# A change to a kernel

A Trainium2 kernel in Tile for eight cores. Each change is traced through the code before it is run; then its result is given, and at the end why.

## The inputs

From the reference program:

~~~python
kernel_name = 'mk_adaln_attn_ffn_d1_seqx_r8_8c3dda'
~~~

The reference program's inputs, by name, type and shape, before any split over the cores:

~~~text
x: bfloat16 [8, 256, 128]
cond_8: bfloat16 [8, 8]
L0_cond_skill_gate: bfloat16 [8, 128, 512]
L0_cond_skill_up: bfloat16 [8, 128, 512]
L0_cond_skill_down: bfloat16 [8, 512, 128]
L0_cond_shared_gate: bfloat16 [128, 512]
L0_cond_shared_up: bfloat16 [128, 512]
L0_cond_shared_down: bfloat16 [512, 128]
L0_attn_Wq: bfloat16 [128, 128]
L0_attn_bq: bfloat16 [128]
L0_attn_Wdown: bfloat16 [128, 32]
L0_attn_bdown: bfloat16 [32]
L0_attn_Wup: bfloat16 [32, 256]
L0_attn_bup: bfloat16 [256]
L0_attn_Wout: bfloat16 [128, 128]
L0_attn_bout: bfloat16 [128]
L0_cond2_W_base: bfloat16 [128, 128]
L0_cond2_b_base: bfloat16 [128]
L0_cond2_As: bfloat16 [8, 16, 128]
L0_cond2_Bs: bfloat16 [8, 128, 16]
L0_ffn_switch_w: bfloat16 [128, 8]
L0_ffn_switch_b: bfloat16 [8]
L0_ffn_w1: bfloat16 [8, 128, 512]
L0_ffn_b1: bfloat16 [8, 512]
L0_ffn_w2: bfloat16 [8, 512, 128]
L0_ffn_b2: bfloat16 [8, 128]
~~~

## The kernel

This version passes the check below.

~~~python
import concourse.bass as bass
from concourse import mybir
from concourse.libnrt import PhysicalAddress, get_dma_mask_from_physical, logical_to_physical_core_id
F32 = mybir.dt.float32
BF = mybir.dt.bfloat16
F16 = mybir.dt.float16
I32 = mybir.dt.int32
U32 = mybir.dt.uint32
ACT = mybir.ActivationFunctionType
ALU = mybir.AluOpType
AX = mybir.AxisListType
NH_PE = (8, 0)
NH_POOL = (4, 6)
NEG = -1.0e30
def input_shard_spec():
    b = ("core_a", "core_b", "hbm")
    return {"x": (b, None, None), "cond_8": (b, None)}
def kernel(tc, ins, outs):
    nc = tc.nc
    out = outs[0]
    i = {k.replace("L0_", ""): v for k, v in ins.items()}
    pe, act, dve, pool, sp = nc.tensor, nc.scalar, nc.vector, nc.gpsimd, nc.sync
    with (
        tc.sbuf_pool(name="const", bufs=1) as cp,
        tc.sbuf_pool(name="work", bufs=2) as wp,
        tc.tile_pool(name="dram", bufs=1, space=bass.MemoryType.DRAM) as dp,
        tc.psum_pool(name="pbig", bufs=2) as pb,
        tc.psum_pool(name="pacc", bufs=1) as pa,
    ):
        def big():
            return pb.tile([128, 1024], F32, tag="big", name="big")
        def bank(tag, shape, dt=F32):
            return pa.tile(shape, dt, tag=tag, name="bank" + tag)
        def sb(shape, dt, name):
            return cp.tile(shape, dt, name=name)
        with tc.manual_schedule():
            condb = sb([128, 8], BF, "condb")
            c0row = i["cond_8"][0:1, :]
            sp.dma_start(out=condb[:], in_=c0row.partition_broadcast(128) if hasattr(c0row, "partition_broadcast") else c0row.broadcast(0, 128))
            x = sb([128, 2, 128], BF, "x")
            act.dma_start(out=x[:], in_=i["x"][0].rearrange("(c p) d -> p c d", c=2))
            wg = [sb([128, 512], BF, f"wg{j}") for j in range(3)]
            wu = [sb([128, 512], BF, f"wu{j}") for j in range(3)]
            wd = [sb([128, 4, 128], BF, f"wd{j}") for j in range(3)]
            sp.dma_start(out=wg[0][:], in_=i["cond_shared_gate"][:, :])
            act.dma_start(out=wu[0][:], in_=i["cond_shared_up"][:, :])
            sp.dma_start(out=wd[0][:], in_=i["cond_shared_down"].rearrange("(p c) d -> p c d", c=4))
            wq = sb([128, 128], BF, "wq")
            act.dma_start(out=wq[:], in_=i["attn_Wq"][:, :])
            wqkv = sb([128, 384], F32, "wqkv")
            act.preload_act_table(ACT.Gelu_apprx_tanh)
            ident = sb([128, 128], BF, "ident")
            pool.memset(ident[:], 0.0)
            pool.affine_select(out=ident[:], in_=ident[:], compare_op=ALU.not_equal, fill=1.0, base=0, pattern=[[-1, 128]], channel_multiplier=1)
            wdown = sb([128, 32], BF, "wdown")
            pool.dma_start(out=wdown[:], in_=i["attn_Wdown"][:, :])
            wup = sb([32, 256], BF, "wup")
            pool.dma_start(out=wup[:], in_=i["attn_Wup"][:, :])
            bdown = sb([32, 1], BF, "bdown")
            pool.dma_start(out=bdown[:], in_=i["attn_bdown"].rearrange("(p o) -> p o", o=1))
            bup = sb([1, 256], BF, "bup")
            pool.dma_start(out=bup[:], in_=i["attn_bup"].rearrange("(o p) -> o p", o=1))
            def warm(n, tag, cols=512):
                z = bank(tag, [128, 512])
                for _ in range(n):
                    pe.matmul(z[:, 0:cols], lhsT=zero[:, 0:128], rhs=zero[:, 0:cols], start=True, stop=True)
            zero = sb([128, 512], BF, "zero")
            dve.memset(zero[:].bitcast(U32), 0)
            identf = sb([128, 128], F32, "identf")
            ident16 = sb([128, 128], F16, "ident16")
            ones = sb([1, 128], BF, "ones")
            dve.memset(ones[:], 1.0)
            tiny = sb([128, 1], F32, "tiny")
            dve.memset(tiny[:], 1e-30)
            sel = sb([128, 128], BF, "sel")
            dve.memset(sel[:].bitcast(U32), 0)
            dve.memset(sel[0:1, :], 1.0)
            dve.memset(sel[32:33, :], 1.0)
            bqkv = sb([128, 384], BF, "bqkv")
            dve.memset(bqkv[:].bitcast(U32), 0)
            boutp = sb([128, 128], BF, "boutp")
            dve.memset(boutp[:].bitcast(U32), 0)
            b2p = sb([128, 128], BF, "b2p")
            dve.memset(b2p[:].bitcast(U32), 0)
            wdf = [None, sb([128, 4, 128], F32, "wdf1"), sb([128, 4, 128], F32, "wdf2")]
            mpad = []
            for c in range(2):
                m = sb([128, 128], BF, f"mpad{c}")
                dve.memset(m[:].bitcast(U32), 0)
                dve.memset(m[:, 8:9], 1.0)
                mpad.append(m)
            rr_ = {}
            condf = sb([128, 8], F32, "condf")
            dve.tensor_copy(condf[:], condb[:])
            cmax = sb([128, 8], F32, "cmax")
            cidx = sb([128, 8], U32, "cidx")
            dve.max_with_indices(out_max=cmax[:], out_indices=cidx[:], in_=condf[:])
            for j in (1, 2):
                for eng, dst, src in ((sp, wg[j], "cond_skill_gate"), (act, wu[j], "cond_skill_up")):
                    r = eng.value_load(cidx[0:1, j - 1:j], min_val=0, max_val=7)
                    eng.dma_start(out=dst[:], in_=i[src][bass.ds(r, 1), :, :].rearrange("e d f -> (e d) f"))
                    rr_[eng is act, j] = r
            for j in (1, 2):
                sp.dma_start(out=wd[j][:], in_=i["cond_skill_down"][bass.ds(rr_[False, j], 1), :, :].rearrange("e (p c) d -> (e p) c d", c=4))
            wdif = sb([128, 1], F32, "wdif")
            dve.tensor_sub(wdif[:], cmax[:, 0:1], cmax[:, 1:2])
            wth = sb([128, 1], F32, "wth")
            act.activation(wth[:], wdif[:], ACT.Tanh, scale=0.5)
            wgt = [None, sb([128, 1], F32, "w0"), sb([128, 1], F32, "w1_")]
            warm(6, "C")
            xT_ps = bank("D", [128, 256], BF)
            for c in range(2):
                pe.transpose(xT_ps[:, c * 128:(c + 1) * 128], x[:, c, :], ident[:])
            xT = sb([128, 256], BF, "xT")
            dve.tensor_copy(xT[:], xT_ps[:])
            warm(4, "C", 128)
            xTf = sb([128, 256], F32, "xTf")
            dve.tensor_scalar(wgt[1][:], wth[:], 0.5, 0.5, ALU.mult, ALU.add)
            dve.tensor_scalar(wgt[2][:], wth[:], -0.5, 0.5, ALU.mult, ALU.add)
            bs = sb([128, 8, 16], BF, "bs")
            sp.dma_start(out=bs[:], in_=i["cond2_Bs"].rearrange("e o r -> o e r"))
            wl = sb([128, 1], BF, "wl")
            sp.dma_start(out=wl[:], in_=bass.AP(c0row.tensor, 0, [[1, 8], [0, 16], [1, 1]]))
            wout = sb([128, 128], BF, "wout")
            sp.dma_start(out=wout[:], in_=i["attn_Wout"][:, :])
            as_ = sb([128, 128], BF, "as_")
            sp.dma_start(out=as_[:], in_=i["cond2_As"].rearrange("e r c -> (e r) c"))
            wbase = sb([128, 128], BF, "wbase")
            sp.dma_start(out=wbase[:], in_=i["cond2_W_base"][:, :])
            sp.dma_start(out=bqkv[0:1, 0:128], in_=i["attn_bq"].rearrange("(o p) -> o p", o=1))
            boutc = sb([128, 1], BF, "boutc")
            sp.dma_start(out=boutc[:], in_=i["attn_bout"].rearrange("(p o) -> p o", o=1))
            bbase = sb([128, 1], BF, "bbase")
            sp.dma_start(out=bbase[:], in_=i["cond2_b_base"].rearrange("(p o) -> p o", o=1))
            sww = sb([128, 8], BF, "sww")
            sp.dma_start(out=sww[:], in_=i["ffn_switch_w"][:, :])
            swb = sb([1, 8], BF, "swb")
            sp.dma_start(out=swb[:], in_=i["ffn_switch_b"].rearrange("(o p) -> o p", o=1))
            w1 = sb([128, 8, 512], BF, "w1")
            w1v = i["ffn_w1"].rearrange("e d f -> d e f")
            w2 = sb([128, 8, 4, 128], BF, "w2")
            w2v = i["ffn_w2"].rearrange("e (p c) d -> p e c d", c=4)
            sp.dma_start(out=w1[:], in_=w1v)
            sp.dma_start(out=w2[:], in_=w2v)
            sp.dma_start(out=boutp[0:1, :], in_=i["attn_bout"].rearrange("(o p) -> o p", o=1))
            sp.dma_start(out=b2p[0:8, :], in_=i["ffn_b2"][:, :])
            pool.tensor_copy(wqkv[:, 0:128], wq[:])
            pool.tensor_copy(identf[:], ident[:])
            pool.tensor_copy(ident16[:], ident[:])
            asf = sb([128, 128], F32, "asf")
            woutf = sb([128, 128], F32, "woutf")
            boutf = sb([128, 1], F32, "boutf")
            swwf = sb([128, 8], F32, "swwf")
            bbf = sb([128, 1], F32, "bbf")
            wl2 = sb([128, 1], F32, "wl2")
            def widen(step):
                if step < 3:
                    pool.tensor_copy(wdf[step][:], wd[step][:])
                else:
                    pool.tensor_scalar(wl2[:], wl[:], 2.0, None, ALU.mult)
                    for dst, src in ((asf, as_), (woutf, wout), (boutf, boutc), (swwf, sww), (bbf, bbase)):
                        pool.tensor_copy(dst[:], src[:])
            iota8 = sb([128, 8], F32, "iota8")
            selm = sb([128, 8, 2], BF, "selm")
            baug = sb([128, 8, 512], BF, "baug")
            def shut():
                pool.iota(iota8[:], pattern=[[1, 8]], base=0, channel_multiplier=0, allow_small_or_imprecise_dtypes=True)
                pool.memset(selm[:], 0.0)
                pool.memset(selm[0:8], NEG)
                pool.affine_select(out=selm[0:8], in_=selm[0:8], compare_op=ALU.not_equal, fill=0.0, base=0, pattern=[[-1, 8], [0, 2]], channel_multiplier=1)
                pool.tensor_copy(baug[:].bitcast(F32), selm[:].bitcast(F32).broadcast_to([128, 8, 256]))
                sp.dma_start(out=baug[8:9], in_=i["ffn_b1"].rearrange("(o e) f -> o e f", o=1))
            cT = [None, None]
            cn = [0, 0]
            parts = {}
            def up(j, c):
                cs = slice(c * 128, (c + 1) * 128)
                if (j, c) == (1, 1):
                    g, u = bank("C", [128, 512])[:], bank("D", [128, 512])[:]
                else:
                    gu = big()
                    g, u = gu[:, 0:512], gu[:, 512:1024]
                for f in range(4):
                    pe.matmul(g[:, f * 128:(f + 1) * 128], lhsT=wg[j][:, f::4], rhs=xT[:, cs], start=True, stop=True)
                for f in range(4):
                    pe.matmul(u[:, f * 128:(f + 1) * 128], lhsT=wu[j][:, f::4], rhs=xT[:, cs], start=True, stop=True)
                ge = wp.tile([128, 512], F32, name="ge", bufs=3)
                act.activation(ge[:], g, ACT.Gelu_apprx_tanh)
                parts[j, c] = ge, u
            def hid(j, c):
                ge, u = parts[j, c]
                h = wp.tile([128, 512], F32, name="h", bufs=3)
                if j == 0:
                    dve.tensor_mul(h[:], ge[:], u)
                else:
                    dve.scalar_tensor_tensor(h[:], ge[:], wgt[j][:], u, ALU.mult, ALU.mult)
                parts[j, c] = h
            def hi(j, c, eng):
                h = parts[j, c]
                hh = wp.tile([128, 512], BF, name="hh", bufs=3)
                hl = wp.tile([128, 512], BF, name="hl", bufs=3)
                parts[j, c] = h, hh, hl
                if eng is act:
                    act.copy(hh[:], h[:])
                else:
                    eng.tensor_copy(hh[:], h[:])
            def lo(j, c, eng):
                h, hh, hl = parts[j, c]
                eng.tensor_sub(hl[:], h[:], hh[:])
                parts[j, c] = hh, hl
            def down(j, c):
                if cT[c] is None:
                    cT[c] = bank("AB"[c], [128, 128])
                w, hs = (wdf[j], (parts[j, c],)) if j and c == 0 else (wd[j], parts[j, c])
                for part in hs:
                    for f in range(4):
                        pe.matmul(cT[c][:], lhsT=w[:, f, :], rhs=part[:, f * 128:(f + 1) * 128], start=(cn[c] == 0), stop=(cn[c] == (15, 23)[c]))
                        cn[c] += 1
            kview = "p (g d) -> p g d"
            vview = "p (d g) -> p g d"
            def four(t):
                return t.rearrange("p (g two d) -> p g two d", two=2, d=8)
            wdT = sb([32, 128], BF, "wdT")
            fa = {}
            def fold_a(step):
                halves = ((0, kview), (1, vview))
                if step == 0:
                    wdT_ps = bank("C", [32, 128], BF)
                    pe.transpose(wdT_ps[:], wdown[:], ident[:])
                    dve.tensor_copy(wdT[:], wdT_ps[:])
                elif step == 5:
                    bkv_ps = bank("B", [64, 256])
                    pe.matmul(bkv_ps[:], lhsT=bdown[:].broadcast_to([32, 64]), rhs=wup[:], start=True, stop=False)
                    pe.matmul(bkv_ps[:], lhsT=ones[:, 0:64], rhs=bup[:], start=False, stop=True)
                    fa["bkv"] = four(bkv_ps[:])
                    fa["bkv32"] = four(bkv_ps[32:33, :])
                elif step == 1:
                    for s, rr in halves:
                        act.copy(bqkv[0:64, 128 + 128 * s:256 + 128 * s].rearrange(rr, d=8), fa["bkv"][:, :, s, :])
                elif step == 2:
                    for s, rr in halves:
                        lo32 = bqkv[32:33, 128 + 128 * s:256 + 128 * s].rearrange(rr, d=8)
                        dve.tensor_sub(lo32, fa["bkv32"][:, :, s, :], lo32)
                elif step == 3:
                    wkv_ps = bank("C", [128, 256])
                    pe.matmul(wkv_ps[:], lhsT=wdT[:], rhs=wup[:], start=True, stop=True)
                    fa["wkv"] = four(wkv_ps[:])
                    for s, rr in halves:
                        act.copy(wqkv[:, 128 + 128 * s:256 + 128 * s].rearrange(rr, d=8), fa["wkv"][:, :, s, :])
            fw = {}
            bsf = sb([128, 128], F32, "bsf")
            woTf = sb([128, 128], F32, "woTf")
            wef = sb([128, 128], F32, "wef")
            wof = sb([128, 128], F32, "wof")
            mf = sb([128, 128], F32, "mf")
            wsf = sb([128, 8], F32, "wsf")
            msf = sb([128, 8], F32, "msf")
            def fold(step):
                if step == 0:
                    bsT_ps = bank("C", [128, 128], BF)
                    pe.transpose(bsT_ps[:], bs[:].rearrange("p e r -> p (e r)"), ident[:])
                    act.activation(bsf[:], bsT_ps[:], ACT.Copy, scale=wl2[:])
                    act.activation(xTf[:], xT[:], ACT.Identity, bias=boutf[:])
                elif step == 1:
                    woT_ps = bank("D", [128, 128], BF)
                    pe.transpose(woT_ps[:], wout[:], ident[:])
                    act.copy(woTf[:], woT_ps[:])
                elif step == 2:
                    we_ps = bank("C", [128, 128])
                    pe.matmul(we_ps[:], lhsT=wbase[:], rhs=ident[:], start=True, stop=False)
                    pe.matmul(we_ps[:], lhsT=asf[:], rhs=bsf[:], start=False, stop=True)
                    wo_ps = bank("D", [128, 128])
                    pe.matmul(wo_ps[:], lhsT=ident[:], rhs=wbase[:], start=True, stop=False)
                    pe.matmul(wo_ps[:], lhsT=bsf[:], rhs=asf[:], start=False, stop=True)
                    fw["e"] = we_ps, wo_ps
                elif step == 3:
                    act.copy(wef[:], fw["e"][0][:])
                    act.copy(wof[:], fw["e"][1][:])
                elif step == 4:
                    ws_ps = bank("D", [128, 8])
                    pe.matmul(ws_ps[:, 0:8], lhsT=wof[:], rhs=swwf[:], start=True, stop=True)
                    m_ps = bank("C", [128, 128])
                    pe.matmul(m_ps[:], lhsT=woTf[:], rhs=wef[:], start=True, stop=True)
                    fw["m"] = ws_ps, m_ps
                elif step == 5:
                    ws_ps, m_ps = fw["m"]
                    act.copy(wsf[:], ws_ps[:, 0:8])
                    act.copy(mf[:], m_ps[:])
                elif step == 6:
                    ms_ps = bank("D", [128, 8])
                    pe.matmul(ms_ps[:], lhsT=woTf[:], rhs=wsf[:], start=True, stop=True)
                    fw["ms"] = ms_ps
                else:
                    act.copy(msf[:], fw["ms"][:])
            st = {}
            def qkv(c, step):
                if step == 0:
                    if c == 0:
                        q_ps = bank("C", [128, 256])
                        v_ps = bank("D", [128, 128])
                    else:
                        b = big()
                        q_ps, v_ps = b[:, 0:256], b[:, 512:640]
                    pe.matmul(q_ps[:], lhsT=sel[:], rhs=bqkv[:, 0:256], start=True, stop=False)
                    pe.matmul(v_ps[:], lhsT=sel[:], rhs=bqkv[:, 256:384], start=True, stop=False)
                    st.setdefault(c, {}).update(q_ps=q_ps, v_ps=v_ps)
                elif step == 1:
                    cf = wp.tile([128, 128], F32, name="cf")
                    act.copy(cf[:], cT[c][:])
                    st.setdefault(c, {})["cf"] = cf
                elif step == 2:
                    cf = st[c]["cf"]
                    pe.matmul(st[c]["q_ps"][:], lhsT=cf[:], rhs=wqkv[:, 0:256], start=False, stop=True)
                    pe.matmul(st[c]["v_ps"][:], lhsT=cf[:], rhs=wqkv[:, 256:384], start=False, stop=True)
                else:
                    qk = wp.tile([128, 256], F32, name="qk")
                    act.copy(qk[:], st[c]["q_ps"][:])
                    st[c]["qk"] = qk
            def vsum(c):
                v_ps = st[c]["v_ps"][:]
                vj = wp.tile([128, 128], BF, name="vj")
                vm = wp.tile([128, 1], F32, name="vm")
                act.activation(vj[:], v_ps, ACT.Abs, bias=tiny[:], accum_out=vm[:])
                st[c]["vm"] = vm
            def vscale(c):
                vs = wp.tile([128, 1], F32, name="vs")
                vi = wp.tile([128, 1], F32, name="vi")
                dve.tensor_scalar(vs[:].bitcast(I32), st[c]["vm"][:].bitcast(I32), 0x7F800000, None, ALU.bitwise_and)
                dg = wp.tile([128, 128], BF, name="dg")
                act.activation(dg[:], ident[:], ACT.Copy, scale=vs[:])
                st[c].update(vs=vs, vi=vi, dg=dg)
            def vscale2(c):
                dve.reciprocal(st[c]["vi"][:], st[c]["vs"][:])
                vv = wp.tile([128, 128], F16, name="vv")
                act.activation(vv[:], st[c]["v_ps"][:], ACT.Copy, scale=st[c]["vi"][:])
                st[c]["vv"] = vv
            hv = [16 - n for n in NH_POOL]
            npe = NH_PE
            def prods(c):
                def views(t):
                    return (t[:, 0:128].rearrange("p (h d) -> p h d", d=8).unsqueeze(3).broadcast_to([128, 16, 8, 16]),
                            t[:, 128:256].rearrange("p (g d) -> p d g", d=8).unsqueeze(1).broadcast_to([128, 16, 8, 16]))
                q4, k4 = views(st[c]["qk"])
                pr = wp.tile([128, 16, 8, 16], F32, name="pr")
                S = wp.tile([128, 16, 16], F32, name="S")
                st[c].update(pr=pr, S=S, q4=q4, k4=k4)
            def score_mul(c, a, b, d0=0, d1=8):
                q4, k4 = st[c]["q4"], st[c]["k4"]
                dve.tensor_mul(st[c]["pr"][:, a:b, d0:d1], q4[:, a:b, d0:d1], k4[:, a:b, d0:d1])
            def score_red(c, a, b):
                dve.tensor_reduce(st[c]["S"][:, a:b], st[c]["pr"][:, a:b].rearrange("p h d g -> p h g d"), AX.X, ALU.add)
            def score_pe(c, d0, d1):
                n = npe[c]
                if d0 == 0:
                    st[c]["S_ps"] = bank("AB"[c], [128, 272])
                o = st[c]["S_ps"][:, 0:n * 16].rearrange("p (h g) -> p h g", g=16)
                for d in range(d0, d1):
                    pe.matmul(o, lhsT=identf[:], rhs=st[c]["pr"][:, 0:n, d, :], start=(d == 0), stop=(d == 7))
            def score_pool(c):
                pr, S, q4, k4 = (st[c][n] for n in ("pr", "S", "q4", "k4"))
                a = hv[c]
                pool.tensor_mul(pr[:, a:], q4[:, a:], k4[:, a:])
                pool.tensor_add(pr[:, a:, 0:4], pr[:, a:, 0:4], pr[:, a:, 4:8])
                pool.tensor_add(pr[:, a:, 0:2], pr[:, a:, 0:2], pr[:, a:, 2:4])
                pool.tensor_add(S[:, a:], pr[:, a:, 0], pr[:, a:, 1])
            def smax(c, step):
                S, n = st[c]["S"], npe[c]
                if n:
                    sp_ = st[c]["S_ps"][:, 0:n * 16].rearrange("p (h g) -> p h g", g=16)
                if step == 0:
                    mx = wp.tile([128, 16], F32, name="mx")
                    st[c]["mx"] = mx
                    if n:
                        dve.tensor_reduce(mx[:, 0:n], sp_, AX.X, ALU.max)
                    dve.tensor_reduce(mx[:, n:], S[:, n:], AX.X, ALU.max)
                else:
                    mx = st[c]["mx"]
                    if n:
                        dve.tensor_sub(S[:, 0:n], sp_, mx[:, 0:n].unsqueeze(2).broadcast_to([128, n, 16]))
                    dve.tensor_sub(S[:, n:], S[:, n:], mx[:, n:].unsqueeze(2).broadcast_to([128, 16 - n, 16]))
                    P = wp.tile([128, 16, 16], F16, name="P")
                    st[c]["P"] = P
                    act.activation(P[:], S[:], ACT.Exp, scale=float(1.0 / 8.0 ** 0.5))
            def psum_(c):
                if not npe[c]:
                    st[c]["S_ps"] = bank("AB"[c], [128, 272])
                sm = st[c]["S_ps"][:, 256:272]
                for g in range(16):
                    pe.matmul(sm, lhsT=ident16[:], rhs=st[c]["P"][:, :, g], start=(g == 0), stop=(g == 15))
            def weigh(c, step):
                P = st[c]["P"]
                if step == 0:
                    rs = wp.tile([128, 16], F16, name="rs")
                    with nc.allow_low_precision(reason="softmax weights are used in fp16"):
                        dve.reciprocal(rs[:], st[c]["S_ps"][:, 256:272])
                    st[c]["rs"] = rs
                elif step == 1:
                    Pn = wp.tile([128, 16, 16], F16, name="Pn")
                    dve.tensor_mul(Pn[:], P[:], st[c]["rs"][:].unsqueeze(2).broadcast_to([128, 16, 16]))
                    pv = wp.tile([128, 16, 8, 16], F16, name="pv")
                    st[c].update(Pn=Pn, pv=pv)
                else:
                    P4 = st[c]["Pn"][:].unsqueeze(2).broadcast_to([128, 16, 8, 16])
                    v4 = st[c]["vv"][:].rearrange("p (d g) -> p d g", d=8).unsqueeze(1).broadcast_to([128, 16, 8, 16])
                    dve.tensor_mul(st[c]["pv"][:], P4, v4)
            def oT(c):
                pv, dg = st[c]["pv"], st[c]["dg"]
                o_ps = bank("AB"[c], [128, 128])
                for g in range(16):
                    pe.matmul(o_ps[:], lhsT=pv[:].rearrange("p h d g -> p (h d) g")[:, :, g], rhs=dg[:], start=(g == 0), stop=(g == 15))
                of = wp.tile([128, 128], F32, name="of")
                act.copy(of[:], o_ps[:])
                st[c]["of"] = of
            def cond2(c, step):
                cs = slice(c * 128, (c + 1) * 128)
                if step == 0:
                    lg_ps = bank("BD"[c], [128, 8])
                    pe.matmul(lg_ps[:], lhsT=bbase[:].broadcast_to([128, 128]), rhs=sww[:], start=True, stop=False)
                    pe.matmul(lg_ps[:], lhsT=ones[:], rhs=swb[:], start=False, stop=False)
                    pe.matmul(lg_ps[:], lhsT=xTf[:, cs], rhs=wsf[:], start=False, stop=False)
                    tT_ps = bank("C", [128, 128])
                    pe.matmul(tT_ps[:], lhsT=wef[:], rhs=xTf[:, cs], start=True, stop=False)
                    st[c].update(lg_ps=lg_ps, tT_ps=tT_ps)
                else:
                    of, lg_ps, tT_ps = (st[c][n] for n in ("of", "lg_ps", "tT_ps"))
                    pe.matmul(lg_ps[:], lhsT=of[:], rhs=msf[:], start=False, stop=True)
                    pe.matmul(tT_ps[:], lhsT=mf[:], rhs=of[:], start=False, stop=True)
                    tT = wp.tile([128, 128], BF, name="tT")
                    act.activation(tT[:], tT_ps[:], ACT.Identity, bias=bbf[:])
                    st[c]["tT"] = tT
            lg = sb([128, 2, 8], F32, "lg")
            lmax = sb([128, 2, 8], F32, "lmax")
            lidx = sb([128, 2, 8], U32, "lidx")
            def route(c, step):
                lg_ps = st[c]["lg_ps"]
                if step == 0:
                    dve.max(lmax[:, c, :], lg_ps[:])
                elif step == 1:
                    dve.max_index(lidx[:, c, :], lmax[:, c, :], lg_ps[:])
                elif step == 2:
                    act.copy(lg[:, c, :], lg_ps[:])
                elif step == 3:
                    dve.tensor_tensor(mpad[c][:, 0:8], iota8[:], lidx[:, c, 0:1].broadcast_to([128, 8]), ALU.is_equal)
                    mT_ps = bank("D", [128, 128])
                    st[c]["mT_ps"] = mT_ps
                elif step == 4:
                    pe.matmul(st[c]["mT_ps"][:], lhsT=mpad[c][:], rhs=ident[:], start=True, stop=True)
                else:
                    mT = wp.tile([128, 128], BF, name="mT")
                    if c == 0:
                        act.copy(mT[:], st[c]["mT_ps"][:])
                    else:
                        dve.tensor_copy(mT[:], st[c]["mT_ps"][:])
                    st[c]["mT"] = mT
            def resid(c):
                xb = bank("C", [128, 128])
                pe.matmul(xb[:], lhsT=ident[:], rhs=x[:, c, :], start=True, stop=False)
                pe.matmul(xb[:], lhsT=sel[:], rhs=boutp[:], start=False, stop=False)
                pe.matmul(xb[:], lhsT=st[c]["of"][:], rhs=woutf[:], start=False, stop=True)
                xs = sb([128, 128], F32, f"xs{c}")
                dve.tensor_copy(xs[:], xb[:])
                y = bank("AB"[c], [128, 128])
                pe.matmul(y[:], lhsT=st[c]["mT"][:], rhs=b2p[:], start=True, stop=False)
                st[c].update(xs=xs, y=y)
            def ffn_z(c, e2):
                tT = st[c]["tT"]
                z = big()
                for e in (2 * e2, 2 * e2 + 1):
                    for f in range(4):
                        o = (e - 2 * e2) * 512 + f * 128
                        pe.matmul(z[:, o:o + 128], lhsT=w1[:, e, f::4], rhs=tT[:], start=(f == 0), stop=False, skip_group_check=True)
                st[c, e2, "z"] = z
            def ffn_g(c, e2):
                z, mT = st[c, e2, "z"], st[c]["mT"]
                for e in (2 * e2, 2 * e2 + 1):
                    for f in range(4):
                        o = (e - 2 * e2) * 512 + f * 128
                        pe.matmul(z[:, o:o + 128], lhsT=baug[:, e, f::4], rhs=mT[:], start=False, stop=True, skip_group_check=True)
                hf = wp.tile([128, 1024], BF, name="hf", bufs=3)
                act.activation(hf[:], z[:], ACT.Gelu_apprx_tanh)
                st[c, e2] = hf
            def ffn_y(c, e2):
                hf, y = st[c, e2], st[c]["y"]
                for e in (2 * e2, 2 * e2 + 1):
                    for f in range(4):
                        o = (e - 2 * e2) * 512 + f * 128
                        pe.matmul(y[:], lhsT=hf[:, o:o + 128], rhs=w2[:, e, f, :], start=False, stop=(e == 7 and f == 3))
            fin = [sb([128, 128], BF, "fin0"), sb([128, 128], BF, "fin1")]
            up(0, 0)
            fold_a(0)
            up(0, 1)
            hid(0, 0)
            fold_a(5)
            fold_a(3)
            hi(0, 0, act)
            hid(0, 1)
            hi(0, 1, pool)
            lo(0, 0, dve)
            up(1, 0)
            up(2, 0)
            hid(1, 0)
            hid(2, 0)
            fold_a(1)
            fold_a(2)
            down(0, 0)
            up(1, 1)
            widen(1)
            up(2, 1)
            hid(1, 1)
            down(1, 0)
            widen(2)
            lo(0, 1, pool)
            hid(2, 1)
            hi(1, 1, act)
            hi(2, 1, act)
            down(2, 0)
            qkv(0, 0)
            qkv(0, 1)
            down(0, 1)
            widen(3)
            lo(1, 1, dve)
            lo(2, 1, dve)
            shut()
            qkv(0, 2)
            qkv(0, 3)
            prods(0)
            score_pool(0)
            vsum(0)
            down(1, 1)
            fold(0)
            score_mul(0, 0, 8, 0, 2)
            score_mul(0, 0, 8, 2, 5)
            score_pe(0, 0, 2)
            vscale(0)
            vscale2(0)
            score_mul(0, 0, 8, 5, 8)
            score_pe(0, 2, 5)
            act.preload_act_table(ACT.Exp)
            score_mul(0, 8, hv[0])
            score_pe(0, 5, 8)
            score_red(0, 8, hv[0])
            fold(1)
            down(2, 1)
            fold(2)
            qkv(1, 1)
            smax(0, 0)
            smax(0, 1)
            qkv(1, 0)
            fold(3)
            psum_(0)
            qkv(1, 2)
            fold(4)
            qkv(1, 3)
            prods(1)
            score_pool(1)
            fold(5)
            weigh(0, 0)
            weigh(0, 1)
            weigh(0, 2)
            fold(6)
            fold(7)
            vsum(1)
            oT(0)
            vscale(1)
            vscale2(1)
            score_mul(1, 0, 5)
            score_red(1, 0, 5)
            cond2(0, 0)
            cond2(0, 1)
            score_mul(1, 5, 10)
            for k in range(5):
                route(0, k)
            ffn_z(0, 0)
            route(0, 5)
            score_red(1, 5, 10)
            smax(1, 0)
            smax(1, 1)
            act.preload_act_table(ACT.Gelu_apprx_tanh)
            ffn_g(0, 0)
            ffn_z(0, 1)
            ffn_g(0, 1)
            psum_(1)
            weigh(1, 0)
            weigh(1, 1)
            weigh(1, 2)
            resid(0)
            ffn_y(0, 0)
            ffn_z(0, 2)
            ffn_g(0, 2)
            cond2(1, 0)
            oT(1)
            ffn_y(0, 1)
            cond2(1, 1)
            for k in range(3):
                route(1, k)
            ffn_z(0, 3)
            ffn_g(0, 3)
            for k in range(3, 6):
                route(1, k)
            ffn_y(0, 2)
            ffn_z(1, 0)
            ffn_g(1, 0)
            ffn_y(0, 3)
            resid(1)
            ffn_z(1, 1)
            ffn_g(1, 1)
            lz = sb([128, 2, 8], F32, "lz")
            dve.tensor_sub(lz[:], lg[:], lmax[:, :, 0:1].broadcast_to([128, 2, 8]))
            th = sb([128, 2, 8], F32, "th")
            act.activation(th[:], lz[:], ACT.Tanh, scale=0.5)
            den = sb([128, 2, 8], F32, "den")
            dve.tensor_scalar(den[:], th[:], -1.0, 1.0, ALU.mult, ALU.add)
            dve.reciprocal(den[:], den[:])
            dve.scalar_tensor_tensor(den[:], th[:], 1.0, den[:], ALU.add, ALU.mult)
            prob = sb([128, 2], F32, "prob")
            dve.tensor_reduce(prob[:], den[:], AX.X, ALU.add)
            dve.reciprocal(prob[:], prob[:])
            def final(c):
                dve.scalar_tensor_tensor(fin[c][:], st[c]["y"][:], prob[:, c:c + 1], st[c]["xs"][:], ALU.mult, ALU.add)
            ffn_y(1, 0)
            final(0)
            ffn_z(1, 2)
            ffn_g(1, 2)
            ffn_y(1, 1)
            ffn_z(1, 3)
            ffn_g(1, 3)
            ffn_y(1, 2)
            ffn_y(1, 3)
            final(1)
        land = dp.tile([2, 8, 128, 128], BF, name="land", addr_space="Local")
        with tc.collective(replica_groups=[list(range(8))], shared_outs=[land[:]], sems=2) as cc:
            for arm in tc.SwitchCoreId([mybir.EngineType.Pool, mybir.EngineType.SP], n=256):
                rank = arm.logical % 8
                here = int(arm) % 128
                def phys(r):
                    return logical_to_physical_core_id(arm.logical - rank + r, arm.node_id_4)
                root = PhysicalAddress.from_phys(phys(0), node_id=arm.node_id_4)
                for c in range(2):
                    cc.remote_dma(land[c, rank], fin[c][:], remote_sem=cc.sems[c], pid=root.pnc, routing_id=root.rid, dma_engine_mask=get_dma_mask_from_physical(here, phys(0)))
                if rank == 0:
                    total = sum(bin(get_dma_mask_from_physical(phys(r), phys(0))).count("1") for r in range(8))
                    for c in range(2):
                        cc.wait_inc(cc.sems[c], total, acquire=[land[c]])
                        nc.sync.dma_start(out=out.rearrange("b (c p) d -> c b p d", c=2)[c], in_=land[c])
~~~

## The check

Each version is built for the chip and then run in the instruction-level simulator with its race detector on. The run must end, and the outputs must be finite and agree with the reference within bounds. A version can fail by a data race, a semaphore race, a deadlock, NaN or inf, wrong values, a read of memory that it has not written, or a refusal by the build. The simulator fills memory that was never written with NaN and refuses most reads of bytes that still belong to an earlier tile. Tile gives a tile its slot at its first write; tiles of one tag take their slots in the order in which the code first writes them, while other ready work may be reordered; a deadlock over slots is found when the kernel is built.

## Change 1, to the kernel above

~~~diff
--- before.py
+++ after.py
@@ -10,7 +10,7 @@
 ALU = mybir.AluOpType
 AX = mybir.AxisListType
 NH_PE = (8, 0)
-NH_POOL = (4, 6)
+NH_POOL = (4, 7)
 NEG = -1.0e30
 def input_shard_spec():
     b = ("core_a", "core_b", "hbm")
@@ -83,11 +83,13 @@
             b2p = sb([128, 128], BF, "b2p")
             dve.memset(b2p[:].bitcast(U32), 0)
             wdf = [None, sb([128, 4, 128], F32, "wdf1"), sb([128, 4, 128], F32, "wdf2")]
+            swb = sb([128, 8], BF, "swb")
+            dve.memset(swb[:].bitcast(U32), 0)
             mpad = []
             for c in range(2):
-                m = sb([128, 128], BF, f"mpad{c}")
+                m = sb([128, 4, 32], BF, f"mpad{c}")
                 dve.memset(m[:].bitcast(U32), 0)
-                dve.memset(m[:, 8:9], 1.0)
+                dve.memset(m[:, :, 8:9], 1.0)
                 mpad.append(m)
             rr_ = {}
             condf = sb([128, 8], F32, "condf")
@@ -134,8 +136,7 @@
             sp.dma_start(out=bbase[:], in_=i["cond2_b_base"].rearrange("(p o) -> p o", o=1))
             sww = sb([128, 8], BF, "sww")
             sp.dma_start(out=sww[:], in_=i["ffn_switch_w"][:, :])
-            swb = sb([1, 8], BF, "swb")
-            sp.dma_start(out=swb[:], in_=i["ffn_switch_b"].rearrange("(o p) -> o p", o=1))
+            sp.dma_start(out=swb[0:1, :], in_=i["ffn_switch_b"].rearrange("(o p) -> o p", o=1))
             w1 = sb([128, 8, 512], BF, "w1")
             w1v = i["ffn_w1"].rearrange("e d f -> d e f")
             w2 = sb([128, 8, 4, 128], BF, "w2")
@@ -147,6 +148,15 @@
             pool.tensor_copy(wqkv[:, 0:128], wq[:])
             pool.tensor_copy(identf[:], ident[:])
             pool.tensor_copy(ident16[:], ident[:])
+            iota8 = sb([128, 8], F32, "iota8")
+            pool.iota(iota8[:], pattern=[[1, 8]], base=0, channel_multiplier=0, allow_small_or_imprecise_dtypes=True)
+            baug = sb([128, 8, 512], BF, "baug")
+            selm = sb([128, 8, 2], BF, "selm")
+            pool.memset(selm[:], 0.0)
+            for f in range(4):
+                pool.memset(selm[32 * f:32 * f + 8], NEG)
+            for f in range(4):
+                pool.affine_select(out=selm[:], in_=selm[:], compare_op=ALU.not_equal, fill=0.0, base=-32 * f, pattern=[[-1, 8], [0, 2]], channel_multiplier=1)
             asf = sb([128, 128], F32, "asf")
             woutf = sb([128, 128], F32, "woutf")
             boutf = sb([128, 1], F32, "boutf")
@@ -160,16 +170,10 @@
                     pool.tensor_scalar(wl2[:], wl[:], 2.0, None, ALU.mult)
                     for dst, src in ((asf, as_), (woutf, wout), (boutf, boutc), (swwf, sww), (bbf, bbase)):
                         pool.tensor_copy(dst[:], src[:])
-            iota8 = sb([128, 8], F32, "iota8")
-            selm = sb([128, 8, 2], BF, "selm")
-            baug = sb([128, 8, 512], BF, "baug")
             def shut():
-                pool.iota(iota8[:], pattern=[[1, 8]], base=0, channel_multiplier=0, allow_small_or_imprecise_dtypes=True)
-                pool.memset(selm[:], 0.0)
-                pool.memset(selm[0:8], NEG)
-                pool.affine_select(out=selm[0:8], in_=selm[0:8], compare_op=ALU.not_equal, fill=0.0, base=0, pattern=[[-1, 8], [0, 2]], channel_multiplier=1)
                 pool.tensor_copy(baug[:].bitcast(F32), selm[:].bitcast(F32).broadcast_to([128, 8, 256]))
-                sp.dma_start(out=baug[8:9], in_=i["ffn_b1"].rearrange("(o e) f -> o e f", o=1))
+                for f in range(4):
+                    sp.dma_start(out=baug[32 * f + 8:32 * f + 9], in_=i["ffn_b1"].rearrange("(o e) f -> o e f", o=1))
             cT = [None, None]
             cn = [0, 0]
             parts = {}
@@ -211,10 +215,10 @@
             def down(j, c):
                 if cT[c] is None:
                     cT[c] = bank("AB"[c], [128, 128])
-                w, hs = (wdf[j], (parts[j, c],)) if j and c == 0 else (wd[j], parts[j, c])
+                w, hs = (wdf[j], (parts[j, c],)) if (j, c) in ((1, 0), (2, 0), (2, 1)) else (wd[j], parts[j, c])
                 for part in hs:
                     for f in range(4):
-                        pe.matmul(cT[c][:], lhsT=w[:, f, :], rhs=part[:, f * 128:(f + 1) * 128], start=(cn[c] == 0), stop=(cn[c] == (15, 23)[c]))
+                        pe.matmul(cT[c][:], lhsT=w[:, f, :], rhs=part[:, f * 128:(f + 1) * 128], start=(cn[c] == 0), stop=(cn[c] == (15, 19)[c]))
                         cn[c] += 1
             kview = "p (g d) -> p g d"
             vview = "p (d g) -> p g d"
@@ -390,33 +394,39 @@
             def weigh(c, step):
                 P = st[c]["P"]
                 if step == 0:
-                    rs = wp.tile([128, 16], F16, name="rs")
-                    with nc.allow_low_precision(reason="softmax weights are used in fp16"):
-                        dve.reciprocal(rs[:], st[c]["S_ps"][:, 256:272])
+                    pv = wp.tile([128, 16, 8, 16], F16, name="pv")
+                    st[c]["pv"] = pv
+                if step < 2:
+                    a, b = ((0, 8), (8, 16))[step]
+                    P4 = P[:, a:b].unsqueeze(2).broadcast_to([128, 8, 8, 16])
+                    v4 = st[c]["vv"][:].rearrange("p (d g) -> p d g", d=8).unsqueeze(1).broadcast_to([128, 8, 8, 16])
+                    dve.tensor_mul(st[c]["pv"][:, a:b], P4, v4)
+                elif step == 2:
+                    rs = wp.tile([128, 16], F32, name="rs")
+                    dve.reciprocal(rs[:], st[c]["S_ps"][:, 256:272])
                     st[c]["rs"] = rs
-                elif step == 1:
-                    Pn = wp.tile([128, 16, 16], F16, name="Pn")
-                    dve.tensor_mul(Pn[:], P[:], st[c]["rs"][:].unsqueeze(2).broadcast_to([128, 16, 16]))
-                    pv = wp.tile([128, 16, 8, 16], F16, name="pv")
-                    st[c].update(Pn=Pn, pv=pv)
-                else:
-                    P4 = st[c]["Pn"][:].unsqueeze(2).broadcast_to([128, 16, 8, 16])
-                    v4 = st[c]["vv"][:].rearrange("p (d g) -> p d g", d=8).unsqueeze(1).broadcast_to([128, 16, 8, 16])
-                    dve.tensor_mul(st[c]["pv"][:], P4, v4)
+                else:
+                    rsT_ps = bank("BD"[c], [128, 128])
+                    rse = wp.tile([128, 16, 8], F32, name="rse")
+                    act.copy(rse[:], st[c]["rs"][:].unsqueeze(2).broadcast_to([128, 16, 8]))
+                    pe.matmul(rsT_ps[:], lhsT=rse[:].rearrange("p h d -> p (h d)"), rhs=identf[:], start=True, stop=True)
+                    rsT = wp.tile([128, 128], F32, name="rsT")
+                    act.copy(rsT[:], rsT_ps[:])
+                    st[c]["rsT"] = rsT
             def oT(c):
                 pv, dg = st[c]["pv"], st[c]["dg"]
                 o_ps = bank("AB"[c], [128, 128])
                 for g in range(16):
                     pe.matmul(o_ps[:], lhsT=pv[:].rearrange("p h d g -> p (h d) g")[:, :, g], rhs=dg[:], start=(g == 0), stop=(g == 15))
                 of = wp.tile([128, 128], F32, name="of")
-                act.copy(of[:], o_ps[:])
+                dve.tensor_mul(of[:], o_ps[:], st[c]["rsT"][:])
                 st[c]["of"] = of
             def cond2(c, step):
                 cs = slice(c * 128, (c + 1) * 128)
                 if step == 0:
                     lg_ps = bank("BD"[c], [128, 8])
                     pe.matmul(lg_ps[:], lhsT=bbase[:].broadcast_to([128, 128]), rhs=sww[:], start=True, stop=False)
-                    pe.matmul(lg_ps[:], lhsT=ones[:], rhs=swb[:], start=False, stop=False)
+                    pe.matmul(lg_ps[:], lhsT=sel[:], rhs=swb[:], start=False, stop=False)
                     pe.matmul(lg_ps[:], lhsT=xTf[:, cs], rhs=wsf[:], start=False, stop=False)
                     tT_ps = bank("C", [128, 128])
                     pe.matmul(tT_ps[:], lhsT=wef[:], rhs=xTf[:, cs], start=True, stop=False)
@@ -440,11 +450,11 @@
                 elif step == 2:
                     act.copy(lg[:, c, :], lg_ps[:])
                 elif step == 3:
-                    dve.tensor_tensor(mpad[c][:, 0:8], iota8[:], lidx[:, c, 0:1].broadcast_to([128, 8]), ALU.is_equal)
+                    dve.tensor_tensor(mpad[c][:, :, 0:8], iota8[:].unsqueeze(1).broadcast_to([128, 4, 8]), lidx[:, c, 0:1].unsqueeze(1).broadcast_to([128, 4, 8]), ALU.is_equal)
                     mT_ps = bank("D", [128, 128])
                     st[c]["mT_ps"] = mT_ps
                 elif step == 4:
-                    pe.matmul(st[c]["mT_ps"][:], lhsT=mpad[c][:], rhs=ident[:], start=True, stop=True)
+                    pe.matmul(st[c]["mT_ps"][:], lhsT=mpad[c][:].rearrange("p f e -> p (f e)"), rhs=ident[:], start=True, stop=True)
                 else:
                     mT = wp.tile([128, 128], BF, name="mT")
                     if c == 0:
@@ -475,7 +485,7 @@
                 for e in (2 * e2, 2 * e2 + 1):
                     for f in range(4):
                         o = (e - 2 * e2) * 512 + f * 128
-                        pe.matmul(z[:, o:o + 128], lhsT=baug[:, e, f::4], rhs=mT[:], start=False, stop=True, skip_group_check=True)
+                        pe.matmul(z[:, o:o + 128], lhsT=baug[32 * f:32 * f + 32, e, f::4], rhs=mT[32 * f:32 * f + 32, :], start=False, stop=True, skip_group_check=True)
                 hf = wp.tile([128, 1024], BF, name="hf", bufs=3)
                 act.activation(hf[:], z[:], ACT.Gelu_apprx_tanh)
                 st[c, e2] = hf
@@ -492,8 +502,8 @@
             hid(0, 0)
             fold_a(5)
             fold_a(3)
-            hi(0, 0, act)
             hid(0, 1)
+            hi(0, 0, pool)
             hi(0, 1, pool)
             lo(0, 0, dve)
             up(1, 0)
@@ -505,28 +515,25 @@
             down(0, 0)
             up(1, 1)
             widen(1)
-            up(2, 1)
             hid(1, 1)
             down(1, 0)
             widen(2)
             lo(0, 1, pool)
-            hid(2, 1)
             hi(1, 1, act)
-            hi(2, 1, act)
             down(2, 0)
             qkv(0, 0)
             qkv(0, 1)
-            down(0, 1)
+            up(2, 1)
             widen(3)
             lo(1, 1, dve)
-            lo(2, 1, dve)
             shut()
             qkv(0, 2)
             qkv(0, 3)
             prods(0)
             score_pool(0)
+            hid(2, 1)
             vsum(0)
-            down(1, 1)
+            down(0, 1)
             fold(0)
             score_mul(0, 0, 8, 0, 2)
             score_mul(0, 0, 8, 2, 5)
@@ -540,49 +547,52 @@
             score_pe(0, 5, 8)
             score_red(0, 8, hv[0])
             fold(1)
+            down(1, 1)
             down(2, 1)
+            qkv(1, 1)
             fold(2)
-            qkv(1, 1)
             smax(0, 0)
             smax(0, 1)
             qkv(1, 0)
             fold(3)
             psum_(0)
+            weigh(0, 0)
+            weigh(0, 2)
+            weigh(0, 1)
             qkv(1, 2)
+            weigh(0, 3)
             fold(4)
             qkv(1, 3)
             prods(1)
             score_pool(1)
             fold(5)
-            weigh(0, 0)
-            weigh(0, 1)
-            weigh(0, 2)
+            oT(0)
             fold(6)
             fold(7)
             vsum(1)
-            oT(0)
+            score_mul(1, 0, 5)
+            cond2(0, 0)
+            cond2(0, 1)
+            score_red(1, 0, 5)
+            score_mul(1, 5, 9)
+            for k in range(5):
+                route(0, k)
             vscale(1)
             vscale2(1)
-            score_mul(1, 0, 5)
-            score_red(1, 0, 5)
-            cond2(0, 0)
-            cond2(0, 1)
-            score_mul(1, 5, 10)
-            for k in range(5):
-                route(0, k)
             ffn_z(0, 0)
             route(0, 5)
-            score_red(1, 5, 10)
+            score_red(1, 5, 9)
+            ffn_z(0, 1)
             smax(1, 0)
             smax(1, 1)
             act.preload_act_table(ACT.Gelu_apprx_tanh)
             ffn_g(0, 0)
-            ffn_z(0, 1)
             ffn_g(0, 1)
             psum_(1)
             weigh(1, 0)
+            weigh(1, 2)
             weigh(1, 1)
-            weigh(1, 2)
+            weigh(1, 3)
             resid(0)
             ffn_y(0, 0)
             ffn_z(0, 2)
~~~

### Trace

1. Hunks in order.
 - `NH_POOL` becomes (4, 7), so `hv` = [12, 9].
 - `swb` becomes [128, 8], zeroed; `mpad` becomes [128, 4, 32] with a one in column 8 of each block; the `swb` DMA goes to row 0.
 - `iota8`, `baug` and `selm` move earlier; `selm` gets NEG at partitions 32f..32f+7 and four `affine_select`s; `shut` sends `ffn_b1` to rows 8, 40, 72, 104.
 - `down` takes the float32 path for (2, 1); the c=1 stop count becomes 19.
 - `weigh` has four steps with `rs`, `rse`, `rsT` and bank B or D; `oT` multiplies by `rsT`.
 - `cond2` uses `sel` with `swb`; `route` writes four mask blocks.
 - `ffn_g` contracts 32 partitions at 32f.
 - The order of `hi`, `up(2,1)`, `hid(2,1)`, `down`, `weigh`, `oT`, `vscale`, `ffn_z(0,1)` changes.

2. Heads for c=1: `score_mul(1, 0, 5)` and `score_mul(1, 5, 9)` with matching reductions cover 0..8; `score_pool` covers 9..15. For c=0, PE takes 0..7, DVE 8..11 and Pool 12..15. All 16 heads of S are written.

3. `swb`: is the bias still added once? `sel` has ones in rows 0 and 32. `swb` row 0 holds the bias and row 32 is zero by `dve.memset(swb[:].bitcast(U32), 0)`, issued before the DMA to overlapping bytes, which Tile orders. The product is the bias on every token.

4. Mask values. For f=0 the select zeroes p = e; for f=1, p - 32 - e = 0; for f=3, p = 96 + e. NEG was set in just those 8-row blocks, so each block keeps NEG off its diagonal. The mask tile gives a one-hot in block rows 0..7 and a one in row 8; rows 9..31 are zero in both operands. Row 32f+8 of `baug` is b1, written after the `tensor_copy` that zeroes it. Each 32-row product gives b1 plus 0 or NEG, as before. In `resid`, `b2p` rows 8..127 are zero, so the extra one-hots add nothing. The values agree.

5. Down counts: c=1 now issues (0,1) two parts × 4 = 8, (1,1) 8, (2,1) 4, total 20, last index 19. c=0 issues 8+4+4 = 16, last index 15. Both stops match, and (2,1) multiplies float32 `wdf[2]` by float32 `h`, written by `widen(2)` and `hid(2,1)` before it.

6. Does a moved tile block a slot? Order of `h`: 00, 01, 10, 20, 11, 21 over 3 slots. h(2,0) can follow `lo(0,0)`; h(1,1) can follow `lo(0,1,pool)`, which waits on Pool's copies and widening, not on `hid(1,1)`; h(2,1) can follow `down(1,0)`. `hh` and `hl` now have three tiles for three slots. For `big`, 00, 01, 10, 20, 21, q(1), z(0,0), z(0,1): z(0,0) takes the slot freed by `hid(2,1)`, z(0,1) the one freed by `vscale2(1)`, which the code places before it. z(0,2) comes after `ffn_g(0,0)` has emptied z(0,0). No cycle appears.

7. Banks. `rsT_ps` for c=0 takes B after `qkv(1, 1)` copied `cT[1]`, and `cond2(0, 0)` takes B after the copy to `rsT`. S sums for c=1 take B after route steps 0 to 2. `rsT_ps` for c=1 takes D after `route(0, 5)` read the mask, then `cond2(1, 0)` takes D. Bank A goes S sums, `oT(0)`, y, each with its reader earlier.

8. Normalisation: `rse` is [token, h, d]; as lhsT with `identf` it gives row (h d), column token, matching `o_ps`. P is at most 1 and `vv` at most about 2 in magnitude, so fp16 `pv` is safe. Calls run 0, 2, 1, 3; step 0 makes `pv`, both halves are written before `oT`, `rs` before step 3. `dve.tensor_mul(of[:], o_ps[:], ...rsT...)` has only one PSUM input. Space changes by roughly 1 KiB, too small to sum.

9. Operand legality in `ffn_g`: `baug[32 * f:32 * f + 32, e, f::4]` and `mT[32 * f:32 * f + 32, :]` share start partitions 0, 32, 64, 96, which the Trainium skill's tensor-engine page lists as legal row positions. The DMA rows at 32f+8 are single partitions, which DMA reaches.

10. Does anything keep the four row tiles apart in PSUM? For e2=0, e=0: f=0 writes z columns 0..127 from row group 0, f=1 columns 128..255 from row group 1, f=2 columns 256..383 and f=3 columns 384..511 from groups 2 and 3. Columns 0..511 float32 are 2 KiB: one bank, all four quadrants. e=1 repeats this in the second bank, and every later pair does likewise. The columns are disjoint, so there is no data dependency among the four.

11. Could queue order close it? The tensor-engine page of the Trainium skill says matmuls on distinct row groups run concurrently, with starts about 4 ns apart, while each streams 128 columns. Its PSUM page states that different row tiles may not access one bank at the same time, and that two such writes into one bank × quadrant raise a collision at 4 or more columns; here there are 128. Disjoint columns do not help, since the conflict is by bank and quadrant.

12. Does Tile insert a wait? Two TensorE instructions get queue order only, which Tile gives as insufficient across row tiles of one bank. In the code the four matmuls follow each other with nothing between, and `skip_group_check=True` relaxes only the group check. Before the change each used all 128 rows, so this overlap did not exist.

13. Ranking: the values, slots, banks and the other operands close. The one fault is the row-tiled `ffn_g` writes, first met at `ffn_g(0, 0)` and repeated in all eight calls. The forecast is a PSUM bank conflict reported as a race; the remaining doubt is whether the detector models row tiles of one engine, which the printed lines do not show.

Verdict before the run: it fails with a data race (chance of passing: 30 in 100).

### Result

The version failed with a data race.

~~~text
concourse.bass_interp.WorkerRaceCondition: Worker process crashed during simulation: 1 (exit code 1), 2 (exit code 1), 3 (exit code 1), 4 (exit code 1), 5 (exit code 1), 6 (exit code 1), 7 (exit code 1), 8 (exit code 1)
Worker 1 raised bass_rust.PsumBankConflict: PSUM bank conflict (core 0): PE WRITE(big_624) and the earlier PE WRITE(big_624) both use PSUM bank 0, partitions 0-31, and nothing orders them: the earlier instruction is PE instruction #330 and engine PE is only synchronized with PE instructions through #296. PSUM collision: two Tensor Engine matmuls from different row tiles (stationary operands at SBUF partitions 0 and 32, tiling mode 32x128) write the same PSUM bank quadrant (partitions 0-127 and 0-127) without ordering. The PE array runs different row tiles of one tiling mode concurrently; on tr [cut]
Prior Instruction I-651 :  PE Matmult wait:S[Activation_88]>=36 out=[dt.float32@big_624_set:[[1024, 128], [1, 128]]] in=[dt.bfloat16@mT_633_set:[[128, 32], [1, 128]], dt.bfloat16@baug_274_set:[[4096, 32], [4, 128]]] start_tensor_calc=False stop_tensor_calc=True tile_size=(32, 128) tile_position=(0, 0) ldweights=False  layer=timed_kernel
Current Instruction I-652 :  PE Matmult out=[dt.float32@big_624_set+128:[[1024, 128], [1, 128]]] in=[dt.bfloat16@mT_633_set+4096:[[128, 32], [1, 128]], dt.bfloat16@baug_274_set+131073:[[4096, 32], [4, 128]]] start_tensor_calc=False stop_tensor_calc=True tile_size=(32, 128) tile_position=(32, 0) ldweights=False  layer=timed_kernel
Prior Instruction Traceback:
File "kernel.py", line 589, in kernel
ffn_g(0, 0)
File "kernel.py", line 488, in ffn_g
pe.matmul(z[:, o:o + 128], lhsT=baug[32 * f:32 * f + 32, e, f::4], rhs=mT[32 * f:32 * f + 32, :], start=False, stop=True, skip_group_check=True)
~~~

## Trying a fix

Steps 10 to 12 found it: I-651 at partition 0 and I-652 at 32 write `big_624` columns 0 and 128, PSUM bank 0, unordered (#330, synchronized through #296); the message is cut. Each bank needs one row tile: rows 0..31 for even `e`, 32..63 for odd.

~~~diff
--- before.py
+++ after.py
@@ -483,8 +483,9 @@
             def ffn_g(c, e2):
                 z, mT = st[c, e2, "z"], st[c]["mT"]
-                for e in (2 * e2, 2 * e2 + 1):
-                    for f in range(4):
+                for f in range(4):
+                    for e in (2 * e2, 2 * e2 + 1):
                         o = (e - 2 * e2) * 512 + f * 128
-                        pe.matmul(z[:, o:o + 128], lhsT=baug[32 * f:32 * f + 32, e, f::4], rhs=mT[32 * f:32 * f + 32, :], start=False, stop=True, skip_group_check=True)
+                        r = 32 * (e - 2 * e2)
+                        pe.matmul(z[:, o:o + 128], lhsT=baug[r:r + 32, e, f::4], rhs=mT[r:r + 32, :], start=False, stop=True, skip_group_check=True)
                 hf = wp.tile([128, 1024], BF, name="hf", bufs=3)
                 act.activation(hf[:], z[:], ACT.Gelu_apprx_tanh)
~~~

Each 2 KiB half of `z` now meets one row tile in all eight calls, while neighbouring matmuls use different tiles and banks. Every block of `baug` and `mT` holds the same rows, so values, counts and space stay. The remaining risks are the full-array `ffn_z` writes before tile 32 in the odd bank, and a fault after `ffn_g(0, 0)` that the stop hid, such as in the c=1 chain. Both look small, so a pass is expected. Chance of passing: 87 in 100.

The patched version passed the check.

The run confirms that one row tile per bank satisfies the check, and that no later fault was hidden; the patched version was not run on a chip. The patch cures the fault without an added wait. It gives up two of the four row positions: the copies of the mask and `b1` at partitions 64 and 96 are still built, but `ffn_g` no longer reads them. Whether the `f`-outer loop order was needed was not tested alone.

## Why change 1 failed

The deciding rule comes from the Trainium skill's PSUM page: different row tiles may not write one bank and quadrant at the same time, and software has to keep them apart. Queue order does not do so.

Before the change, `lhsT=baug[:, e, f::4], rhs=mT[:]` made each of these matmuls use all 128 rows, so `ffn_g` had no two row tiles.

A chip would be exposed to it as well: the page reports measured collisions (error 1004) for row tiles writing at least 4 columns per matmul, and here there are 128.

The trace in hindsight. The forecast was right. Steps 10 to 12 decided it, and they hold.

The result settles step 13's doubt: the detector does model row tiles of one engine.

The patched version keeps the hunks of steps 2 to 8, and its pass bears out their conclusions as a whole: the build found no deadlock over slots, and the outputs agree within the bounds. For step 4 this covers the 32-row products at partitions 0 and 32; those at 64 and 96 were never run to the end.

To carry over. When a change slices the contraction rows of matmuls to different 32-partition starts, check whether matmuls with different row positions write the same PSUM bank and quadrant with no wait to order them. Within one tiling mode, disjoint columns and queue order do not keep them apart.
